# A change to a kernel

A Trainium2 kernel in raw Bass. Each change is traced through the code before it is run; then its result is given, and at the end why.

## The inputs

From the reference program:

~~~python
kernel_name = 'mk_seq_preln_d2_jaxref_r4_cd4da0'
~~~

The reference program's inputs, by name, type and shape:

~~~text
L0_attn_x: float32 [8, 1024, 256]
L0_attn_w_qkv: float32 [768, 256]
L0_attn_w_o: float32 [256, 256]
L0_attn_ln1_g: float32 [256]
L0_attn_ln1_b: float32 [256]
L0_attn_ln2_g: float32 [256]
L0_attn_ln2_b: float32 [256]
L0_attn_mlp_w1: float32 [1024, 256]
L0_attn_mlp_b1: float32 [1024]
L0_attn_mlp_w2: float32 [256, 1024]
L0_attn_mlp_b2: float32 [256]
L0_ffn_W_r: float32 [256, 256]
L0_ffn_W_k: float32 [256, 256]
L0_ffn_W_v: float32 [256, 256]
L0_ffn_mu_r: float32 [256]
L0_ffn_mu_k: float32 [256]
L1_attn_in_proj_w: float32 [1024, 256]
L1_attn_conv_w: float32 [512, 1, 4]
L1_attn_x_proj_w: float32 [96, 512]
L1_attn_dt_proj_w: float32 [512, 64]
L1_attn_dt_proj_b: float32 [512]
L1_attn_A_log: float32 [512, 16]
L1_attn_D: float32 [512]
L1_attn_out_proj_w: float32 [256, 512]
L1_ffn_Wr: float32 [256, 8]
L1_ffn_br: float32 [8]
L1_ffn_W1: float32 [8, 256, 1024]
L1_ffn_b1: float32 [8, 1024]
L1_ffn_W2: float32 [8, 1024, 256]
L1_ffn_b2: float32 [8, 256]
~~~

## The kernel

This version passes the check below. Parts that the changes do not touch are left out, as marked.

~~~python
from contextlib import ExitStack
import concourse.bass as bass
from concourse import mybir
ALU = mybir.AluOpType
ACT = mybir.ActivationFunctionType
AX = mybir.AxisListType
F32 = mybir.dt.float32
BF16 = mybir.dt.bfloat16
U32 = mybir.dt.uint32
P = 128
CREDIT = 4
class Sem:
    def __init__(self, nc, ctx, name, per=1, step=1):
        self.sem = ctx.enter_context(nc.semaphore(name))
        self.per, self.step = per, step
    def at(self, i, k=1):
        return self.sem, (CREDIT + i * self.per + k) * self.step
# ... lines 18 to 31 stand in the diff
}
ATT0 = 7
AFTER = ATT0 + 32 + LAG + 1
def uses_of(stage, step):
# ... lines 36 to 63 left out
    if stage == "middle":
# ... lines 65 to 68 left out
        if step < 12:
            return [(f"c{step - 8}", (0, 1, 6, 7)[step - 8])]
        if step == 12:
            return [("low", 2)]
        if step < 17:
# ... lines 74 to 85 stand in the diff
    if stage == "route":
        return [("pick", 4)]
    if stage == "expert":
        g, m = divmod(step, 10)
        return [(f"e{g}.{m}", 4 + m % 2)]
    return []
def weave(long, short, long_cost, short_cost):
    flat = [[(s, i, k) for s, i in run for k in range(len(STEPS[s]))] for run in (long, short)]
    order, spent, at = [], [0.0, 0.0], 0
# ... lines 95 to 116 left out
def build_block_stack(nc, d):
    BATCH, SEQ, D = d["x"].shape
    KD = D // P
    GT = 4
    G = GT * P
    GROUPS = SEQ // G
    HEADS, HD = 16, 16
    WINDOW = 128
    FF = d["mlp_w1T"].shape[1]
    KF = FF // P
    ED = d["out_wT"].shape[0]
    KE = ED // P
    NS = d["A_log"].shape[1]
    RANK = d["dt_wT"].shape[0]
    TAPS = d["conv_w"].shape[1]
    EXPERTS, _, MFF = d["W1"].shape
    KM = MFF // P
    EPS = 1e-5
# ... lines 135 to 144 stand in the diff
    for stage, i, step in order:
        for name, bank in uses_of(stage, step):
            uses[stage, i, name] = Use(bank, counted[bank], signalled[bank])
            counted[bank] += 1
            signalled[bank] += not (stage == "scan" and name[0] == "y")
    with ExitStack() as ctx:
        def sb(name, shape, dt=F32):
            return ctx.enter_context(nc.sbuf_tensor(name, shape, dt))
        banks = [ctx.enter_context(nc.psum_tensor(f"bank{i}", [P, 512], F32)) for i in range(8)]
        filled = [ctx.enter_context(nc.semaphore(f"filled{i}")) for i in range(8)]
        drained = [ctx.enter_context(nc.semaphore(f"drained{i}")) for i in range(8)]
        def free(u):
            return drained[u.bank], CREDIT + u.n
        def full(u):
            return filled[u.bank], CREDIT + u.f + 1
        def gone(u):
            return drained[u.bank], CREDIT + u.n + 1
# ... lines 162 to 170 left out
        w_dt = sb("w_dt", [RANK, ED])
        w_out = sb("w_out", [P, KE, D])
        w_route = sb("w_route", [P, KD, EXPERTS])
        b_route = sb("b_route", [1, EXPERTS])
# ... lines 175 to 181 stand in the diff
        band_first = sb("band_first", [P, 2, P])
        ones_row = sb("ones_row", [1, P])
        power = sb("power", [P, GT])
        col = {}
# ... lines 186 to 192 left out
        y = sb("y", [P, GT, D])
        z = sb("z", [P, GT, D])
        ao = z[:, :, :].rearrange("p t c -> p (t c)").rearrange("p (r a k t) -> p r a k t", r=2, a=2, k=KD)
        x1 = sb("x1", [P, GROUPS, GT, D])
# ... lines 197 to 203 stand in the diff
        rden_wide = sb("rden_wide", [P, D])
        aT = sb("aT", [P, KD, G])
# ... lines 206 to 212 left out
        diff = region_f[:, 4 * G:6 * G].rearrange("p (k t) -> p k t", k=KD)
        xp_tail = sb("xp_tail", [P, KE, TAPS - 1])
        zs = sb("zs", [P, KE, G])
        xc = sb("xc", [P, KE, G])
# ... lines 217 to 229 stand in the diff
        mean = sb("mean", [P, KD])
        scores = sb("scores", [1, 8])
        top = sb("top", [1, 8])
# ... lines 233 to 243 stand in the diff
        def sem(name, per=1, step=1):
            s = Sem(nc, ctx, name, per, step)
# ... lines 246 to 253 stand in the diff
        class Norm:
            def __init__(self, name, per):
                self.stats = sb(f"stats_{name}", [P, GT, 6])
                self.mean_var = sb(f"mean_var_{name}", [P, GT, 2])
# ... lines 258 to 276 left out
        tail_ready = sem("tail_ready")
        sp_in = sem("sp_in", 4)
# ... lines 279 to 292 stand in the diff
        pick_ready = sem("pick_ready")
        x_view = d["x"].rearrange("b (g t p) c -> (b g) p t c", g=GROUPS, p=P)
        out_view = d["out"].rearrange("b (g t p) c -> (b g) p t c", g=GROUPS, p=P)
        def flat(ap):
            return ap.rearrange("p t c -> p (t c)")
# ... lines 298 to 304 stand in the diff
                return probT[:, slot, :]
            if slot < 4:
                return x1[:, g, 2 * (slot - 2):2 * (slot - 2) + 2, :].rearrange("p t c -> p (t c)")
            return nT[:, slot - 4, 1:1 + G]
        def pe_transposes(e, src, u0, u1):
            for c, use in enumerate((u0, u1)):
                e.wait_ge(*free(use))
                for t in range(GT):
                    ins = e.transpose(banks[use.bank][:, t * P:(t + 1) * P], src[:, t, c * P:(c + 1) * P], ident[:, :])
                ins.then_inc(filled[use.bank], 1)
        def pe_product_T(e, use, lhsT, rhs, parts, rows=P):
            e.wait_ge(*free(use))
            for n in range(parts):
                ins = e.matmul(banks[use.bank][0:rows, :], lhsT(n), rhs(n), start=(n == 0), stop=(n == parts - 1))
            ins.then_inc(filled[use.bank], 1)
        def pe_product_rows(e, use, n, srcT, weight, parts, bias=None):
            e.wait_ge(*free(use))
# ... lines 322 to 332 left out
        def pe_front(e, i):
            g = i % GROUPS
            def use(name):
                return uses["front", i, name]
            def scores_of(n):
# ... lines 338 to 340 left out
                rows = slice(32 * q, 32 * q + 32)
# ... lines 342 to 349 left out
                ins.then_inc(filled[at.bank], 1)
            def turn(n):
                at = use(f"p{n}")
                e.wait_ge(*free(at))
# ... lines 354 to 358 left out
                ins.then_inc(filled[at.bank], 1)
            def values_of(last):
# ... lines 361 to 363 left out
                if k == 0:
                    e.wait_ge(*free(at))
                e.wait_ge(*gone(use(f"p{last}")))
                for m, (par, half) in enumerate(((0, 0), (0, 1), (1, 0), (1, 1))):
# ... lines 368 to 374 stand in the diff
                if p == PAIRS - 1:
                    e.wait_ge(*rden_wide_ready.at(i, c + 1))
# ... lines 377 to 379 left out
                    ins.then_inc(filled[at.bank], 1)
# ... lines 381 to 446 left out
        def pe_middle(e, i):
            def use(name):
                return uses["middle", i, name]
# ... lines 450 to 467 left out
            e.wait_ge(*gone(use("low")))
            for m in range(KE):
                pe_product_T(e, use(f"dt{m}"), lambda n: w_dt[:, m * P:(m + 1) * P], lambda n: dbc[0:RANK, :], 1)
                yield
# ... lines 472 to 507 stand in the diff
            yield
            yield
# ... lines 510 to 512 left out
        def pe_route(e, b):
            at = uses["route", b, "pick"]
            e.wait_ge(*mean_ready.at(b))
            e.wait_ge(*free(at))
            for k in range(KD):
                e.matmul(banks[at.bank][0:1, 0:EXPERTS], mean[:, k:k + 1], w_route[:, k, :], start=(k == 0), stop=False)
            e.matmul(banks[at.bank][0:1, 0:EXPERTS], ones_row[:, 0:1], b_route[:, :],
                     start=False, stop=True).then_inc(filled[at.bank], 1)
# ... lines 521 to 536 left out
        def act_transposed(e, pair, out, func=ACT.Copy, scale=None, bias=None):
# ... lines 538 to 546 left out
        def act_front(e, i):
            g = i % GROUPS
            def use(name):
                return uses["front", i, name]
# ... lines 551 to 611 left out
            for m in range(KD):
                at = use(f"rk{m}")
                e.wait_ge(*full(at))
                e.activation(aT[:, m, :], banks[at.bank][:, :], ACT.Relu).then_inc(drained[at.bank], 1)
            yield
            for n in range(GT // 2):
                at = use(f"rr{n}")
                e.wait_ge(*full(at))
                e.activation(tiles(z, n), banks[at.bank][:, :], ACT.Tanh, scale=0.5).then_inc(drained[at.bank], 1)
# ... lines 621 to 626 left out
        def act_middle(e, i):
            def use(name):
# ... lines 629 to 635 stand in the diff
                e.activation(zs[:, m, :], banks[at.bank][:, :], ACT.Silu).then_inc(drained[at.bank], 1)
                yield
            for m in range(KE):
                at = use(f"c{m}")
                e.wait_ge(*full(at))
                e.activation(xc[:, m, :], banks[at.bank][:, :], ACT.Silu).then_inc(drained[at.bank], 1)
# ... lines 642 to 649 stand in the diff
            e.wait_ge(*sp_in.at(i, 4))
            e.activation(delta[:, :, :], delta[:, :, :], ACT.Exp).then_inc(sp_exp.sem, 1)
            e.wait_ge(*sp_exp.at(i))
            for m in range(KE):
                e.activation(delta[:, m, :], delta[:, m, :], ACT.Ln, bias=1.0).then_inc(sp_ln.sem, 1)
            yield
# ... lines 656 to 683 stand in the diff
            g = i % GROUPS
            yield from range(4)
            if i > 1:
                e.wait_ge(*mean_sum.at(i // 2 - 1))
            for c in range(KD):
                at = uses["back", i, f"t5.{c}"]
                e.wait_ge(*full(at))
                e.activation(y4T[:, c, g * G:(g + 1) * G], banks[at.bank][:, :], ACT.Copy,
                             accum_out=sums[:, g, c:c + 1]).then_inc(drained[at.bank], 1)
# ... lines 693 to 695 left out
        def act_expert(e, b):
            e.wait_ge(*w_picked.at(b, 4))
            for g in range(GROUPS):
                for m in range(KM):
                    at = uses["expert", b, f"e{g}.{m}"]
                    e.wait_ge(*full(at))
                    e.activation(hT[:, m, :], banks[at.bank][:, :], ACT.Relu,
                                 bias=e_b1[:, m:m + 1]).then_inc(drained[at.bank], 1)
# ... lines 704 to 720 left out
        def dve_head(e, i):
# ... lines 722 to 731 left out
            if i:
                e.wait_ge(*full(uses["front", i - 1, "t4.1"]))
            if i > 1:
                e.wait_ge(*full(uses["back", i - 2, "t5.1"]))
            dve_apply(e, ln_h, i, 1, y, z)
            yield
        def dve_front(e, i):
            g = i % GROUPS
            def use(name):
                return uses["front", i, name]
# ... lines 742 to 745 left out
            for m in range(KD):
                at = use(f"k{m}")
                e.wait_ge(*full(at))
                e.tensor_copy(kT[:, m, WINDOW:WINDOW + G], banks[at.bank][:, :]).then_inc(drained[at.bank], 1)
                yield
            for n in range(GT // 2):
                at = use(f"v{n}")
# ... lines 753 to 759 stand in the diff
            for n in range(32 + LAG + 1):
                if n and n % PAIRS == 0 and n <= 32:
                    c = n // PAIRS - 1
# ... lines 763 to 766 left out
                if n < 32:
                    c, p = divmod(n, PAIRS)
                    at = use(f"s{n}")
                    e.wait_ge(*full(at))
                    if n >= RING:
                        e.wait_ge(*full(use(f"p{n - RING}")))
# ... lines 773 to 824 left out
            for n in range(GT // 2):
                at = use(f"rv{n}")
                e.wait_ge(*full(at))
                e.wait_ge(*gone(use(f"rr{n}")))
                e.scalar_tensor_tensor(out=tiles(z, n), in0=tiles(z, n), scalar=1.0, in1=banks[at.bank][:, :],
                                       op0=ALU.add, op1=ALU.mult).then_inc(drained[at.bank], 1)
            for n in range(GT // 2):
                xs = tiles(x1[:, g, :, :], n)
                e.wait_ge(*gone(use(f"rv{n}")))
                e.scalar_tensor_tensor(out=xs, in0=tiles(z, n), scalar=0.5, in1=xs,
                                       op0=ALU.mult, op1=ALU.add).then_inc(x2_ready.sem, 1)
# ... lines 836 to 842 left out
        def dve_middle(e, i):
            g = i % GROUPS
# ... lines 845 to 851 stand in the diff
                e.wait_ge(*tail_ready.at(i // 2))
                ins = e.tensor_copy(xpT[:, :, 0:TAPS - 1], xp_tail[:, :, :])
            ins.then_inc(xp_ready.sem, 1)
            for m in range(KE):
                at = use(f"x{m}")
                e.wait_ge(*full(at))
                e.tensor_copy(xpT[:, m, TAPS - 1:TAPS - 1 + G], banks[at.bank][:, :]).then_inc(drained[at.bank], 1)
                yield
            yield from range(9)
            for m in range(KE):
                at = use(f"dt{m}")
                e.wait_ge(*full(at))
                if i:
                    e.wait_ge(*full(uses["back", i - 1, "w1"]))
                e.tensor_scalar(delta[:, m, :], banks[at.bank][:, :], col["dt_b"][:, m:m + 1], 40.0,
                                ALU.add, ALU.min).then_inc(sp_in.sem, 1)
                yield
            yield
            for m in range(KE):
                at = use(f"dt{m}")
                e.wait_ge(*sp_ln.at(i, m + 1))
                e.scalar_tensor_tensor(out=delta[:, m, :], in0=banks[at.bank][:, :], scalar=col["dt_b"][:, m:m + 1],
                                       in1=delta[:, m, :], op0=ALU.add, op1=ALU.max).then_inc(drained[at.bank], 1)
            for m in range(KE):
                e.wait_ge(*gone(use(f"dt{m}")))
# ... lines 877 to 945 stand in the diff
            if i > 1:
                e.wait_ge(*out_stored.at(i // 2 - 1, 2))
            for n in range(GT // 2):
                at = uses["back", i, f"w{n}"]
                e.wait_ge(*full(at))
                e.tensor_tensor(tiles(x3[:, g, :, :], n), banks[at.bank][:, :], tiles(x1[:, g, :, :], n),
                                ALU.add).then_inc(drained[at.bank], 1)
# ... lines 953 to 957 left out
            e.wait_ge(*full(uses["front", min(i + 1, 2 * BATCH - 1), "t4.1"]))
# ... lines 959 to 978 left out
        def dve_expert(e, b):
            for g in range(GROUPS):
                yield from range(KM)
                for n in range(GT // 2):
# ... lines 983 to 985 left out
                    e.tensor_tensor(xs, banks[at.bank][:, :], xs, ALU.add).then_inc(drained[at.bank], 1)
                    yield
        def pool_rstd(e, ln, i, k):
            e.wait_ge(*ln.stat.at(i, 2 * k + 2))
            e.wait_ge(*ln.out.at(i, k))
            e.tensor_scalar(ln.rstd[:, :], ln.mean_var[:, :, 1], EPS, None, ALU.add).then_inc(ln.power.sem, 1)
# ... lines 992 to 1000 left out
        def pool_front(e, i):
            g = i % GROUPS
            def use(name):
                return uses["front", i, name]
# ... lines 1005 to 1014 stand in the diff
                if n > LAG and (n - LAG - 1) % PAIRS == PAIRS - 1:
                    c = (n - LAG - 1) // PAIRS
                    e.wait_ge(*gone(use(f"a{c}")))
                    e.tensor_tensor(aT[:, :, c * P:(c + 1) * P], ao[:, c % 2, 0, :, :], ao[:, c % 2, 1, :, :],
                                    ALU.mult).then_inc(aT_ready.sem, 1)
                if n and n % PAIRS == 0 and n <= 32:
                    c = n // PAIRS - 1
                    e.wait_ge(*rden_ready.at(i, c + 1))
                    if c:
                        e.wait_ge(*full(use(f"a{c - 1}")))
# ... lines 1025 to 1031 left out
            e.tensor_tensor(x1[:, g, :, :], x_in[:, :, :], y[:, :, :], ALU.add).then_inc(base_sum.sem, 1)
# ... lines 1033 to 1042 left out
            e.tensor_tensor(diff, nT[:, :, 1:1 + G], nT[:, :, 0:G], ALU.subtract).then_inc(diff_ready.sem, 1)
            yield
            for m in range(KD):
                e.wait_ge(*gone(use(f"rk{m}")))
                e.tensor_tensor(aT[:, m, :], aT[:, m, :], aT[:, m, :], ALU.mult).then_inc(k_sq.sem, 1)
# ... lines 1048 to 1054 left out
        def pool_middle(e, i):
            yield from range(11)
            if i % 2 == 0:
                for m in range(KE):
                    e.wait_ge(*gone(uses["middle", i, f"x{m}"]))
# ... lines 1060 to 1087 stand in the diff
            yield
            yield
            pool_rstd(e, ln_b, i, 0)
# ... lines 1091 to 1099 left out
        def sp_front(e, i):
            yield from range(AFTER + 2)
            if i + 1 < 2 * BATCH:
# ... lines 1103 to 1130 stand in the diff
        def sp_route(e, b):
            e.wait_ge(*pick_ready.at(b))
            pick = e.value_load(top_i[0:1, 0:1], min_val=0, max_val=EXPERTS - 1)
            e.wait_ge(*full(uses["front", min(2 * b + 2, 2 * BATCH - 1), "t4.1"]))
# ... lines 1135 to 1140 left out
            e.dma_start(e_b1[:, :], d["b1"][bass.ds(pick, 1)].rearrange("e p k -> (e p) k")).then_inc(w_picked.sem, 16)
            e.dma_start(e_b2[:, :], d["b2"][bass.ds(pick, 1)]).then_inc(w_picked.sem, 16)
# ... lines 1143 to 1157 left out
        WEIGHTS = (
# ... lines 1159 to 1165 left out
            (w_dt[:, :], d["dt_wT"]),
            (w_out[:, :, :], d["out_wT"].rearrange("(k p) n -> p k n", p=P)),
# ... lines 1168 to 1174 stand in the diff
        def run(e, head, front, middle, scan, back, route, expert):
            stages = {"head": head, "front": front, "middle": middle, "scan": scan, "back": back,
# ... lines 1177 to 1182 left out
            for (stage, i), rest in begun.items():
                assert next(rest, "end") == "end", (stage, i)
        def constants(e):
# ... lines 1186 to 1193 stand in the diff
            for s in sems:
                e.sem_inc(s.sem, CREDIT * s.step)
            for n in range(8):
                e.sem_inc(filled[n], CREDIT)
                e.sem_inc(drained[n], CREDIT)
# ... lines 1199 to 1204 stand in the diff
        @block.gpsimd
# ... lines 1206 to 1212 stand in the diff
            e.wait_ge(s_chain, 3)
            e.affine_select(out=ident[:, :], in_=ident[:, :], compare_op=ALU.not_equal, fill=1.0, base=0,
# ... lines 1215 to 1226 left out
        def _(e):
            e.memset(col["own"], 0.0).then_inc(s_dve, 1)
# ... lines 1229 to 1238 left out
            e.wait_ge(s_w, 16 * len(WEIGHTS))
            e.wait_ge(s_pool, 1)
# ... lines 1241 to 1255 stand in the diff
        def _(e):
            constants(e)
# ... lines 1258 to 1295 left out
~~~

## The check

Each version is built for the chip and then run in the instruction-level simulator with its race detector on. The run must end, and the outputs must be finite and agree with the reference within bounds. A version can fail by a data race, a semaphore race, a deadlock, NaN or inf, wrong values, a read of memory that it has not written, or a refusal by the build. The simulator fills memory that was never written with NaN and refuses most reads of bytes that still belong to an earlier tile.

## Change 1, to the kernel above

~~~diff
--- before.py
+++ after.py
@@ -18,14 +18,17 @@
 class Use:
     def __init__(self, bank, n, f):
         self.bank, self.n, self.f = bank, n, f
-ATT, LAG, RING, SUM_AT = 2.2, 2, 4, 3
+ATT, LAG, RING = 2.2, 2, 4
 QUAD = 4
+AHEAD, SUM_AT, GATE_AT = 4, 3, 4
+TILES = 64
+VECTOR_TILE = 3
 STEPS = {
     "head": [3] * 4,
     "front": [4] + [1] * 4 + [1.5] * 2 + [ATT] * (32 + LAG + 1)
     + [3, 3, 3, 4, 4, 4, 3.5, 3.5, 3, 4, 10, 2, 2, 3, 3, 3, 3],
     "middle": [1.7] * 8 + [3.4] * 4 + [4] + [1] * 4 + [4, 4],
-    "scan": [1.5] * (64 + 1 + SUM_AT),
+    "scan": [1.5] * (TILES + GATE_AT),
     "back": [3.5, 3.5, 3, 3, 3],
     "route": [10],
     "expert": ([1.7] * 8 + [7] * 2) * 2,
@@ -74,12 +77,13 @@
             return [(f"dt{step - 13}", (3, 0, 1, 6)[step - 13])]
         return []
     if stage == "scan":
-        out = [("b0", 4), ("b1", 5)] if step == 0 else []
-        if step % 2 == 0 and 0 < step < 64 and step // 2 + 1 < 32:
-            out.append((f"b{step // 2 + 1}", 4 + (step // 2 + 1) % 2))
-        if step >= 4 and step % 4 == SUM_AT and (step - SUM_AT) // 2 % 16 == 2:
-            half = (step - SUM_AT) // 32
-            out += [(f"y{half}.0", 6), (f"y{half}.1", 7)]
+        out = [("c", 7), ("b", 7)] if step == 0 else []
+        if step == 0:
+            out += [("d0", 4), ("d1", 5)]
+        elif step + 1 < TILES:
+            out.append((f"d{step + 1}", 4 + (step + 1) % 2))
+        if step >= 3 + SUM_AT and (step - 3 - SUM_AT) % 16 == 0 and step < TILES:
+            out.append((f"y{(step - 3 - SUM_AT) // 16}", 6))
         return out
     if stage == "back":
         return {0: [("w0", 4)], 1: [("w1", 5)], 4: [("t5.0", 4), ("t5.1", 5)]}.get(step, [])
@@ -135,10 +139,8 @@
     MASKED = -1e30
     QSCALE = float(HD) ** -0.5
     PAIRS = HEADS // 2
-    H = G // 2
-    CB = 4
-    STEPS_S = 4 * NS
-    assert WINDOW == P and SEQ % G == 0 and HD == 16 and GROUPS == 2 and STEPS_S == 64
+    EL = P // NS
+    assert WINDOW == P and SEQ % G == 0 and HD == 16 and GROUPS == 2 and ED // EL == TILES and KE * 16 == TILES
     order = schedule(BATCH)
     counted, signalled = [0] * 8, [0] * 8
     uses = {}
@@ -175,7 +177,10 @@
         vecs = sb("vecs", [P, 64])
         conv_w = sb("conv_w", [P, KE, TAPS])
         conv_diag = sb("conv_diag", [P, KE, TAPS, P])
-        a_neg = sb("a_neg", [P, KE, NS])
+        a_rep = sb("a_rep", [P, TILES])
+        pick_b = sb("pick_b", [RANK + 2 * NS, 2, NS, EL])
+        own_row = sb("own_row", [P, EL])
+        sum_n = sb("sum_n", [P, 4, 32])
         b2_rows = sb("b2_rows", [P, D])
         ident = sb("ident", [P, P])
         band = sb("band", [P, 2, P])
@@ -197,7 +202,7 @@
         nT = sb("nT", [P, KD, 1 + G])
         last_n = sb("last_n", [P, KD, 1])
         kT = sb("kT", [P, KD, WINDOW + G])
-        v_pad = sb("v_pad", [P, 1 + GT, PAIRS, 2, 2, HD])
+        v_pad = sb("v_pad", [P, 1 + GT, PAIRS, 3, HD])
         neg_max = sb("neg_max", [P, 2, HEADS])
         den = sb("den", [P, 2, HEADS])
         rden = sb("rden", [P, HEADS])
@@ -217,13 +222,13 @@
         dbc = sb("dbc", [RANK + 2 * NS, G])
         delta = sb("delta", [P, KE, G])
         u = sb("u", [P, KE, G])
-        state = sb("state", [P, NS, KE])
-        region_s = sb("region_s", [P, 4 * KE * H])
-        bx = region_s[:, 0:2 * KE * H].rearrange("p (r e t) -> p r e t", r=2, e=KE)
-        hc = region_s[:, 2 * KE * H:4 * KE * H].rearrange("p (r e t) -> p r e t", r=2, e=KE)
+        state = sb("state", [P, TILES])
+        region_s = sb("region_s", [P, 8 * G])
         xpT = region_s[:, 0:KE * (TAPS - 1 + G)].rearrange("p (e t) -> p e t", e=KE)
-        c_rows = sb("c_rows", [P, 2, CB, H])
-        decay = sb("decay", [P, RING, 2, H])
+        d_rows = sb("d_rows", [P, 6, G])
+        D_RING, U_RING = 6, 12
+        b_rows = sb("b_rows", [P, G])
+        c_rows = sb("c_rows", [P, G])
         x3 = sb("x3", [P, GROUPS, GT, D])
         y4T = sb("y4T", [P, KD, SEQ])
         sums = sb("sums", [P, GROUPS, KD])
@@ -233,11 +238,13 @@
         top_i = sb("top_i", [1, 8], U32)
         e_b1 = sb("e_b1", [P, KM])
         e_b2 = sb("e_b2", [1, D])
-        c_dram = nc.dram_tensor("c_rows_dram", (NS, G), F32, kind="Internal").ap()
+        delta_dram = nc.dram_tensor("delta_dram", (2, ED, G), F32, kind="Internal").ap()
+        u_dram = nc.dram_tensor("u_dram", (2, ED, G), F32, kind="Internal").ap()
         s_w = ctx.enter_context(nc.semaphore("weights_landed"))
         s_pool = ctx.enter_context(nc.semaphore("gpsimd_constants"))
         s_diag = ctx.enter_context(nc.semaphore("conv_diag_built"))
-        s_act = ctx.enter_context(nc.semaphore("a_neg_built"))
+        s_a = ctx.enter_context(nc.semaphore("a_log_landed"))
+        s_act = ctx.enter_context(nc.semaphore("a_rep_built"))
         s_chain = ctx.enter_context(nc.semaphore("constants_step"))
         s_dve = ctx.enter_context(nc.semaphore("vector_constants"))
         sems = []
@@ -246,8 +253,10 @@
             sems.append(s)
             return s
         x_landed = sem("x_landed", 1, 16)
-        c_stored = sem("c_stored", 1, 16)
-        c_landed = [sem(f"c_landed{n}", 4, 16) for n in range(2)]
+        d_stored = sem("delta_stored", KE, 16)
+        u_stored = sem("u_stored", KE, 16)
+        d_landed = [sem(f"delta_landed{n}", 0, 16) for n in range(D_RING)]
+        u_landed = [sem(f"u_landed{n}", 0, 16) for n in range(U_RING)]
         w_picked = sem("w_picked", 4, 16)
         w_back = sem("w_back", 2, 16)
         out_stored = sem("out_stored", 2, 16)
@@ -279,14 +288,13 @@
         sp_exp = sem("sp_exp")
         sp_ln = sem("sp_ln", 4)
         u_ready = sem("u_ready", 4)
-        bx_ready = sem("bx_ready", 32)
-        h_used = sem("h_used", 64)
-        decay_ready = sem("decay_ready", 64)
-        h_ready = sem("h_ready", 64)
-        hc_ready = sem("hc_ready", 32)
-        hc_used = sem("hc_used", 32)
-        state_ready = sem("state_ready", 48)
-        yg_ready = sem("yg_ready", 2)
+        bc_ready = sem("bc_ready")
+        bx_ready = sem("bx_ready", TILES - TILES // 4)
+        bx_own = sem("bx_own", TILES // 4)
+        hc_ready = sem("hc_ready", TILES)
+        summed = sem("summed", TILES // 4)
+        state_ready = sem("state_ready", TILES)
+        yg_ready = sem("yg_ready", KE)
         mean_sum = sem("mean_sum")
         mean_ready = sem("mean_ready")
         max_ready = sem("max_ready")
@@ -298,7 +306,27 @@
         def tiles(t, n):
             return flat(t[:, 2 * n:2 * n + 2, :])
         def states_kept(i, k):
-            return state_ready.sem, CREDIT + (i // 2) * 96 + (64 if i % 2 else 0) + (min(k, 32) if i % 2 else k)
+            return state_ready.sem, CREDIT + (i // 2) * TILES + (TILES if i % 2 else k)
+        def landed(sems_of_slots, i, k):
+            n = i * TILES + k
+            s = sems_of_slots[n % len(sems_of_slots)]
+            return s.sem, (CREDIT + n // len(sems_of_slots) + 1) * 16
+        def rows_of(i, k):
+            slot = (i * TILES + k) % U_RING
+            return region_s[:, slot * G:(slot + 1) * G] if slot < 8 else u[:, slot - 8, :]
+        def delta_of(i, k):
+            return d_rows[:, (i * TILES + k) % D_RING, :]
+        def place(k):
+            m, j = divmod(k, 16)
+            r, q = divmod(j, 4)
+            return m, q, r
+        def block_of(k):
+            m, q, r = place(k)
+            return 16 * m + 4 * q + r
+        def bx_done(i, k):
+            if k % 4 == VECTOR_TILE:
+                return bx_own.at(i, k // 4 + 1)
+            return bx_ready.at(i, k - k // 4 + 1)
         def turned(g, n):
             slot = n % TURNED
             if slot < 2:
@@ -368,7 +396,7 @@
                     for q in range(QUAD):
                         n = last - QUAD + 1 + q
                         ins = e.matmul(banks[at.bank][32 * q:32 * q + 32, k * P:(k + 1) * P],
-                                       v_pad[:, c + half, QUAD * k + q, par, :, :].rearrange("p b d -> p (b d)"),
+                                       v_pad[:, c + half, QUAD * k + q, par:par + 2, :].rearrange("p b d -> p (b d)"),
                                        turned(g, n)[:, (2 * par + half) * P:(2 * par + half + 1) * P],
                                        start=(m == 0), stop=(m == 3), skip_group_check=True)
                 ins.then_inc(values_done.sem, 1)
@@ -472,36 +500,34 @@
             yield
             yield
         def pe_scan(e, i):
-            def rows_b(r):
-                half, n = divmod(r, NS)
-                at = uses["scan", i, f"b{r}"]
-                pick = ident[0:RANK + 2 * NS, RANK + n:RANK + n + 1].broadcast_to([RANK + 2 * NS, P])
+            def use(name):
+                return uses["scan", i, name]
+            def rows_bc(name, j):
+                at = use(name)
                 e.wait_ge(*free(at))
-                e.matmul(banks[at.bank][:, 0:H], pick, dbc[:, half * H:(half + 1) * H],
+                e.matmul(banks[at.bank][:, :], pick_b[:, j, :, :].rearrange("k n e -> k (n e)"), dbc[:, :],
                          start=True, stop=True).then_inc(filled[at.bank], 1)
-            def sum_pair(half, n):
-                pairs = half * 8 + n // 2 + 1
-                e.wait_ge(*hc_ready.at(i, 2 * pairs))
-                for part in range(2):
-                    at = uses["scan", i, f"y{half}.{part}"]
-                    if n == 1:
-                        e.wait_ge(*free(at))
-                    e.matmul(banks[at.bank][:, :], ident[:, :], flat(hc[:, n // 2 % 2, 2 * part:2 * part + 2, :]),
-                             start=(n == 1), stop=(n == NS - 1)).then_inc(hc_used.sem, 1)
+            def sums(b):
+                m, _, r = place(4 * b)
+                at = use(f"y{m}")
+                if r == 0:
+                    e.wait_ge(*free(at))
+                e.wait_ge(*hc_ready.at(i, 4 * b + 4))
+                for q in range(4):
+                    ins = e.matmul(banks[at.bank][32 * q:32 * q + 32, :], sum_n[:, r, :], rows_of(i, 4 * b + q),
+                                   start=(r == 0), stop=(r == 3), skip_group_check=True)
+                ins.then_inc(summed.sem, 1)
             e.wait_ge(*gone(uses["middle", i, "low"]))
-            rows_b(0)
-            rows_b(1)
+            rows_bc("c", 1)
+            rows_bc("b", 0)
             for k in range(len(STEPS["scan"])):
-                if k < 64 and k % 2 == 0 and k and k // 2 + 1 < 2 * NS:
-                    rows_b(k // 2 + 1)
-                if k >= 4 and k % 4 == SUM_AT:
-                    pair = (k - SUM_AT) // 4 - 1
-                    sum_pair(pair // 8, 2 * (pair % 8) + 1)
+                if k >= 3 + SUM_AT and (k - 3 - SUM_AT) % 4 == 0 and k - SUM_AT < TILES:
+                    sums((k - 3 - SUM_AT) // 4)
                 yield
         def pe_back(e, i):
             def use(name):
                 return uses["back", i, name]
-            e.wait_ge(*yg_ready.at(i, 2))
+            e.wait_ge(*yg_ready.at(i, KE))
             for n in range(GT // 2):
                 pe_product_rows(e, use(f"w{n}"), n, lambda k, t: delta[:, k, t], lambda k: w_out[:, k, :], KE)
                 yield
@@ -629,7 +655,7 @@
                 return uses["middle", i, name]
             yield from range(4)
             if i:
-                e.wait_ge(*yg_ready.at(i - 1, 2))
+                e.wait_ge(*yg_ready.at(i - 1, KE))
             for m in range(KE):
                 at = use(f"z{m}")
                 e.wait_ge(*full(at))
@@ -642,8 +668,6 @@
                 yield
             at = use("low")
             e.wait_ge(*full(at))
-            if i:
-                e.wait_ge(*c_stored.at(i - 1))
             e.activation(dbc[:, :], banks[at.bank][0:RANK + 2 * NS, :], ACT.Copy).then_inc(drained[at.bank], 1)
             yield
             yield from range(3)
@@ -656,28 +680,38 @@
             yield
             yield
         def act_scan(e, i):
+            def use(name):
+                return uses["scan", i, name]
             def decays(k):
-                half, n, part = k // 32, k // 2 % NS, k % 2
-                e.wait_ge(*u_ready.at(i, 4))
-                if k > 3:
-                    e.wait_ge(*h_ready.at(i, k - 3))
-                for j in range(2):
-                    m = 2 * part + j
-                    ins = e.activation(decay[:, k % RING, j, :], delta[:, m, half * H:(half + 1) * H], ACT.Exp,
-                                       scale=a_neg[:, m, n:n + 1])
-                ins.then_inc(decay_ready.sem, 1)
+                at = use(f"d{k}")
+                e.wait_ge(*landed(d_landed, i, k))
+                e.wait_ge(*free(at))
+                j = block_of(k)
+                e.activation(banks[at.bank][:, :], delta_of(i, k), ACT.Exp,
+                             scale=a_rep[:, j:j + 1]).then_inc(filled[at.bank], 1)
             def keep_state(k):
-                half, n, part = k // 32, k // 2 % NS, k % 2
-                if i % 2 == 0 or half == 0:
-                    e.wait_ge(*h_ready.at(i, k + 1))
-                    e.activation(state[:, n, 2 * part:2 * part + 2], bx[:, k // 2 % 2, 2 * part:2 * part + 2, H - 1],
-                                 ACT.Copy).then_inc(state_ready.sem, 1)
+                if i % 2 == 0:
+                    e.wait_ge(*gone(use(f"d{k}")))
+                    e.activation(state[:, k:k + 1], rows_of(i, k)[:, G - 1:G], ACT.Copy).then_inc(state_ready.sem, 1)
+            if i == 0:
+                e.wait_ge(s_a, 16 * NS)
+                e.activation(a_rep[:, :], a_rep[:, :], ACT.Exp).then_inc(s_act, 1)
+                e.wait_ge(s_act, 1)
+                e.activation(a_rep[:, :], a_rep[:, :], ACT.Copy, scale=-1.0).then_inc(s_act, 1)
+                e.wait_ge(s_act, 2)
+            for name, rows in (("c", c_rows), ("b", b_rows)):
+                at = use(name)
+                e.wait_ge(*full(at))
+                if i:
+                    e.wait_ge(*hc_ready.at(i - 1, TILES))
+                ins = e.activation(rows[:, :], banks[at.bank][:, :], ACT.Copy)
+                ins.then_inc(drained[at.bank] if name == "c" else bc_ready.sem, 1)
             decays(0)
             decays(1)
             for k in range(len(STEPS["scan"])):
-                if k + 2 < 64:
-                    decays(k + 2)
-                if 0 < k <= 64:
+                if k and k + 1 < TILES:
+                    decays(k + 1)
+                if 0 < k <= TILES:
                     keep_state(k - 1)
                 yield
         def act_back(e, i):
@@ -753,7 +787,7 @@
                 e.wait_ge(*full(at))
                 for par in range(2):
                     ins = e.tensor_copy(
-                        v_pad[:, 1 + 2 * n:3 + 2 * n, :, par, par, :],
+                        v_pad[:, 1 + 2 * n:3 + 2 * n, :, 2 * par, :],
                         banks[at.bank][:, :].rearrange("p (t a b d) -> p t a b d", t=2, b=2, d=HD)[:, :, :, par, :])
                 ins.then_inc(drained[at.bank], 1)
                 yield
@@ -845,7 +879,7 @@
             def use(name):
                 return uses["middle", i, name]
             if i:
-                e.wait_ge(*hc_used.at(i - 1, 32))
+                e.wait_ge(*summed.at(i - 1, TILES // 4))
             if g == 0:
                 ins = e.memset(xpT[:, :, 0:TAPS - 1], 0.0)
             else:
@@ -877,69 +911,41 @@
                 e.tensor_tensor(u[:, m, :], delta[:, m, :], xc[:, m, :], ALU.mult).then_inc(u_ready.sem, 1)
             yield
         def dve_scan(e, i):
-            def place(k):
-                return k // 32, k // 2 % NS, k % 2
+            def use(name):
+                return uses["scan", i, name]
             def times_b(k):
-                half, n, part = place(k)
-                es, ts = slice(2 * part, 2 * part + 2), slice(half * H, (half + 1) * H)
-                at = uses["scan", i, f"b{k // 2}"]
-                e.wait_ge(*full(at))
-                e.wait_ge(*u_ready.at(i, 4))
-                if k == 0 and i % 2 == 0:
-                    e.wait_ge(*tail_ready.at(i // 2))
-                if k > 3:
-                    e.wait_ge(*h_used.at(i, k - 3))
-                    e.wait_ge(*states_kept(i, k - 3))
-                if n % 2 and k >= 6:
-                    e.wait_ge(*hc_ready.at(i, 2 * ((k // 2 - 1) // 2)))
-                ins = e.tensor_tensor(
-                    bx[:, k // 2 % 2, es, :], u[:, es, ts],
-                    banks[at.bank][:, 0:H].rearrange("p (o t) -> p o t", o=1).broadcast_to([P, 2, H]), ALU.mult)
-                if part:
-                    ins.then_inc(drained[at.bank], 1)
-                else:
-                    ins.then_inc(bx_ready.sem, 1)
+                at, rows = use("b"), rows_of(i, k)
+                e.wait_ge(*full(at))
+                e.wait_ge(*landed(u_landed, i, k))
+                ins = e.tensor_tensor(rows, rows, banks[at.bank][:, :], ALU.mult)
+                ins.then_inc(bx_own.sem, 1)
+                if k + 4 >= TILES:
+                    e.wait_ge(*bx_own.at(i, TILES // 4))
+                    e.wait_ge(*bc_ready.at(i))
+                    e.sem_inc(drained[at.bank], 1)
             def run_h(k):
-                half, n, part = place(k)
-                first = i % 2 == 0 and half == 0
-                e.wait_ge(*decay_ready.at(i, k + 1))
-                if part == 0:
-                    e.wait_ge(*bx_ready.at(i, k // 2 + 1))
-                else:
-                    e.wait_ge(*gone(uses["scan", i, f"b{k // 2}"]))
-                if not first:
-                    if half:
-                        e.wait_ge(*states_kept(i, k - 31))
-                    else:
-                        e.wait_ge(*states_kept(i - 1, k + 33))
-                for j in range(2):
-                    m = 2 * part + j
-                    ins = e.tensor_tensor_scan(
-                        bx[:, k // 2 % 2, m, :], decay[:, k % RING, j, :], bx[:, k // 2 % 2, m, :],
-                        0.0 if first else state[:, n, m:m + 1], ALU.mult, ALU.add)
-                ins.then_inc(h_ready.sem, 1)
-            def gate(half):
-                ts = slice(half * H, (half + 1) * H)
-                e.wait_ge(*hc_used.at(i, 16 * half + 16))
-                for m in range(KE):
-                    at, j = uses["scan", i, f"y{half}.{m // 2}"], m % 2
-                    ins = e.scalar_tensor_tensor(
-                        out=xc[:, m, ts], in0=xc[:, m, ts], scalar=col["D"][:, m:m + 1],
-                        in1=banks[at.bank][:, j * H:(j + 1) * H], op0=ALU.mult, op1=ALU.add)
-                    if j:
-                        ins.then_inc(drained[at.bank], 1)
-                e.wait_ge(*gone(uses["scan", i, f"y{half}.0"]))
-                e.wait_ge(*gone(uses["scan", i, f"y{half}.1"]))
-                e.wait_ge(*decay_ready.at(i, 64 if half else 36))
-                e.tensor_tensor(delta[:, :, ts], xc[:, :, ts], zs[:, :, ts], ALU.mult).then_inc(yg_ready.sem, 1)
-            times_b(0)
+                at, rows = use(f"d{k}"), rows_of(i, k)
+                e.wait_ge(*full(at))
+                e.wait_ge(*bx_done(i, k))
+                if i % 2:
+                    e.wait_ge(*states_kept(i - 1, k + 1))
+                e.tensor_tensor_scan(rows, banks[at.bank][:, :], rows, state[:, k:k + 1] if i % 2 else 0.0,
+                                     ALU.mult, ALU.add).then_inc(drained[at.bank], 1)
+            def gate(m):
+                at = use(f"y{m}")
+                e.wait_ge(*summed.at(i, 4 * m + 4))
+                e.scalar_tensor_tensor(out=xc[:, m, :], in0=xc[:, m, :], scalar=col["D"][:, m:m + 1],
+                                       in1=banks[at.bank][:, :], op0=ALU.mult, op1=ALU.add).then_inc(drained[at.bank], 1)
+                e.wait_ge(*gone(at))
+                e.wait_ge(*d_stored.at(i, m + 1))
+                e.tensor_tensor(delta[:, m, :], xc[:, m, :], zs[:, m, :], ALU.mult).then_inc(yg_ready.sem, 1)
             for k in range(len(STEPS["scan"])):
-                if k < 64:
-                    if k + 1 < 64:
-                        times_b(k + 1)
+                if k + 1 < TILES and (k + 1) % 4 == VECTOR_TILE:
+                    times_b(k + 1)
+                if k < TILES:
                     run_h(k)
-                if k > 4 and k % 32 == SUM_AT:
-                    gate(k // 32 - 1)
+                if k >= 15 + GATE_AT and (k - 15 - GATE_AT) % 16 == 0:
+                    gate((k - 15 - GATE_AT) // 16)
                 yield
         def dve_back(e, i):
             g = i % GROUPS
@@ -1005,10 +1011,10 @@
             e.wait_ge(*full(use("t1.0")))
             if g == 0:
                 e.memset(kT[:, :, 0:WINDOW], 0.0)
-                ins = e.memset(v_pad[:, 0, :, :, :, :], 0.0)
+                ins = e.memset(v_pad[:, 0, :, :, :], 0.0)
             else:
                 e.tensor_copy(kT[:, :, 0:WINDOW], kT[:, :, G:G + WINDOW])
-                ins = e.tensor_copy(v_pad[:, 0, :, :, :, :], v_pad[:, GT, :, :, :, :])
+                ins = e.tensor_copy(v_pad[:, 0, :, :, :], v_pad[:, GT, :, :, :])
             ins.then_inc(carry_in.sem, 1)
             yield from range(7)
             for n in range(32 + LAG + 1):
@@ -1060,28 +1066,24 @@
                 e.tensor_copy(xp_tail[:, :, :], xpT[:, :, G:G + TAPS - 1]).then_inc(tail_ready.sem, 1)
             yield from range(8)
         def pool_scan(e, i):
+            def times_b(k):
+                if k % 4 != VECTOR_TILE:
+                    rows = rows_of(i, k)
+                    e.wait_ge(*landed(u_landed, i, k))
+                    e.tensor_tensor(rows, rows, b_rows[:, :], ALU.mult).then_inc(bx_ready.sem, 1)
             def times_c(k):
-                n, part, r = k // 2 % NS, k % 2, k // 2
-                es = slice(2 * part, 2 * part + 2)
-                pair = k // 4
-                e.wait_ge(*h_ready.at(i, k + 1))
-                e.wait_ge(*c_landed[r // CB % 2].at(i, r // CB // 2 + 1))
-                if n % 2:
+                rows = rows_of(i, k)
+                e.wait_ge(*gone(uses["scan", i, f"d{k}"]))
+                if i % 2 == 0:
                     e.wait_ge(*states_kept(i, k + 1))
-                elif pair > 1:
-                    e.wait_ge(*hc_used.at(i, 2 * (pair - 1)))
-                e.tensor_tensor(
-                    bx[:, 1, es, :] if n % 2 else hc[:, n // 2 % 2, es, :], bx[:, r % 2, es, :],
-                    c_rows[:, r // CB % 2, r % CB:r % CB + 1, :].broadcast_to([P, 2, H]),
-                    ALU.mult).then_inc(h_used.sem, 1)
-                if n % 2 and part:
-                    e.wait_ge(*h_used.at(i, k + 1))
-                    for q in range(2):
-                        es = slice(2 * q, 2 * q + 2)
-                        e.tensor_tensor(hc[:, n // 2 % 2, es, :], hc[:, n // 2 % 2, es, :], bx[:, 1, es, :],
-                                        ALU.add).then_inc(hc_ready.sem, 1)
+                e.tensor_tensor(rows, rows, c_rows[:, :], ALU.mult).then_inc(hc_ready.sem, 1)
+            e.wait_ge(*bc_ready.at(i))
+            times_b(0)
+            times_b(1)
             for k in range(len(STEPS["scan"])):
-                if 0 < k <= 64:
+                if k + 2 < TILES:
+                    times_b(k + 2)
+                if 0 < k <= TILES:
                     times_c(k - 1)
                 yield
         def pool_back(e, i):
@@ -1103,28 +1105,39 @@
                 e.wait_ge(*base_sum.at(i))
                 e.dma_start(x_in[:, :, :], x_view[i + 1]).then_inc(x_landed.sem, 16)
             yield from range(15)
-        def load_c(e, i, block):
-            half, n0 = divmod(block, NS // CB)
-            if block > 1:
-                e.wait_ge(*h_used.at(i, 8 * (block - 1)))
-            elif i:
-                e.wait_ge(*h_used.at(i - 1, 64))
-            e.dma_start(c_rows[:, block % 2, :, :], c_dram[n0 * CB:(n0 + 1) * CB, half * H:(half + 1) * H].rearrange(
-                "(o n) t -> o n t", o=1).broadcast_to([P, CB, H])).then_inc(c_landed[block % 2].sem, 16)
         def sp_middle(e, i):
-            yield from range(12)
-            e.wait_ge(*gone(uses["middle", i, "low"]))
-            if i:
-                e.wait_ge(*c_landed[1].at(i - 1, 4))
-                e.wait_ge(*c_landed[0].at(i - 1, 4))
-            e.dma_start(c_dram, dbc[RANK + NS:RANK + 2 * NS, :]).then_inc(c_stored.sem, 16)
-            e.wait_ge(*c_stored.at(i))
-            load_c(e, i, 0)
-            yield from range(7)
+            yield from range(18)
+            for m in range(KE):
+                e.wait_ge(*gone(uses["middle", i, f"dt{m}"]))
+                e.dma_start(delta_dram[i % 2, m * P:(m + 1) * P, :], delta[:, m, :]).then_inc(d_stored.sem, 16)
+            for m in range(KE):
+                e.wait_ge(*u_ready.at(i, m + 1))
+                e.dma_start(u_dram[i % 2, m * P:(m + 1) * P, :], u[:, m, :]).then_inc(u_stored.sem, 16)
+            yield
         def sp_scan(e, i):
+            def load(k):
+                m, rows = place(k)[0], slice(EL * block_of(k), EL * block_of(k) + EL)
+                if k % 16 == 0:
+                    e.wait_ge(*d_stored.at(i, m + 1))
+                if k >= D_RING:
+                    e.wait_ge(*full(uses["scan", i, f"d{k - D_RING}"]))
+                e.dma_start(delta_of(i, k), delta_dram[i % 2, rows, :].rearrange(
+                    "(o e) t -> o e t", o=1).broadcast_to([NS, EL, G])).then_inc(
+                        d_landed[(i * TILES + k) % D_RING].sem, 16)
+                if k == 0:
+                    e.wait_ge(*u_stored.at(i, KE))
+                    if i % 2 == 0:
+                        e.wait_ge(*tail_ready.at(i // 2))
+                if k >= U_RING:
+                    e.wait_ge(*summed.at(i, (k - U_RING) // 4 + 1))
+                e.dma_start(rows_of(i, k), u_dram[i % 2, rows, :].rearrange(
+                    "(o e) t -> o e t", o=1).broadcast_to([NS, EL, G])).then_inc(
+                        u_landed[(i * TILES + k) % U_RING].sem, 16)
+            for k in range(AHEAD):
+                load(k)
             for k in range(len(STEPS["scan"])):
-                if k % (2 * CB) == 0 and k // (2 * CB) + 1 < 2 * NS // CB:
-                    load_c(e, i, k // (2 * CB) + 1)
+                if k + AHEAD < TILES:
+                    load(k + AHEAD)
                 yield
         def sp_back(e, i):
             yield from range(5)
@@ -1168,7 +1181,6 @@
             (w_route[:, :, :], d["Wr"].rearrange("(k p) n -> p k n", p=P)),
             (b_route[:, :], d["br"]),
             (conv_w[:, :, :], d["conv_w"].rearrange("(k p) n -> p k n", p=P)),
-            (a_neg[:, :, :], d["A_log"].rearrange("(k p) n -> p k n", p=P)),
             (b2_rows[:, :], d["mlp_b2"].broadcast_to([P, D])),
         ) + MLP_WEIGHTS + tuple((col[n], d[n]) for n in (
             "ln1_g", "ln1_b", "ln2_g", "ln2_b", "mlp_b1", "mu_r", "mu_k", "dt_b", "D"))
@@ -1186,8 +1198,7 @@
             e.wait_ge(s_w, 16 * len(WEIGHTS))
             e.wait_ge(s_pool, 1)
             e.wait_ge(s_dve, 3)
-            e.wait_ge(s_diag, 1)
-            e.wait_ge(s_act, 2)
+            e.wait_ge(s_diag, 3)
         block = ctx.enter_context(nc.Block())
         @block.sync
         def _(e):
@@ -1199,6 +1210,9 @@
             for dst, src in WEIGHTS:
                 e.dma_start(dst, src).then_inc(s_w, 16)
             e.dma_start(x_in[:, :, :], x_view[0]).then_inc(x_landed.sem, 16)
+            for n in range(NS):
+                e.dma_start(a_rep[EL * n:EL * n + EL, :], d["A_log"][:, n:n + 1].rearrange("(j e) o -> e (j o)", e=EL),
+                            allow_slow_non_contiguous=True).then_inc(s_a, 16)
             constants(e)
             run(e, sp_head, sp_front, sp_middle, sp_scan, sp_back, sp_route, sp_expert)
             e.wait_ge(*out_stored.at(BATCH - 1, 2))
@@ -1206,7 +1220,7 @@
         def _(e):
             e.memset(ident[:, :], 0.0).then_inc(s_chain, 1)
             e.memset(band[:, :, :], 0.0).then_inc(s_chain, 1)
-            e.memset(v_pad[:, :, :, :, :, :], 0.0)
+            e.memset(v_pad[:, :, :, :, :], 0.0)
             e.memset(ones_row[:, :], 1.0)
             e.memset(power[:, :], -0.5)
             e.memset(kT[:, :, :], 0.0).then_inc(s_chain, 1)
@@ -1241,15 +1255,20 @@
             for m in range(KE):
                 for k in range(TAPS):
                     ins = e.tensor_scalar(conv_diag[:, m, k, :], ident[:, :], conv_w[:, m, k:k + 1], None, ALU.mult)
+            for j in range(2):
+                at = RANK + j * NS
+                e.tensor_copy(pick_b[:, j, :, :], ident[0:RANK + 2 * NS, at:at + NS].rearrange(
+                    "k (n o) -> k n o", o=1).broadcast_to([RANK + 2 * NS, NS, EL]))
+            e.memset(sum_n[:, :, :], 0.0).then_inc(s_diag, 1)
+            e.tensor_reduce(own_row[:, :], ident[:, :].rearrange("p (n e) -> p e n", e=EL), AX.X, ALU.add).then_inc(s_diag, 1)
+            e.wait_ge(s_diag, 2)
+            for r in range(4):
+                ins = e.tensor_copy(sum_n[:, r, EL * r:EL * r + EL], own_row[:, :])
             ins.then_inc(s_diag, 1)
             constants(e)
             run(e, dve_head, dve_front, dve_middle, dve_scan, dve_back, dve_route, dve_expert)
         @block.scalar
         def _(e):
-            e.wait_ge(s_w, 16 * len(WEIGHTS))
-            e.activation(a_neg[:, :, :], a_neg[:, :, :], ACT.Exp).then_inc(s_act, 1)
-            e.wait_ge(s_act, 1)
-            e.activation(a_neg[:, :, :], a_neg[:, :, :], ACT.Copy, scale=-1.0).then_inc(s_act, 1)
             constants(e)
             run(e, act_head, act_front, act_middle, act_scan, act_back, act_route, act_expert)
         @block.tensor
~~~

### Trace

1. The diff in order.
- Step constants: TILES=64, AHEAD=4, SUM_AT=3, GATE_AT=4. The scan has 68 steps.
- `uses_of`: c and b on bank 7, d{k} on banks 4/5, y{m} on bank 6.
- Buffers: a_rep, pick_b, own_row, sum_n, three-slot v_pad, state, region_s, d_rows, b_rows, c_rows, and DRAM copies of delta and u.
- Semaphores: s_a, d_stored, u_stored, d_landed[6], u_landed[12], bc_ready, bx_own, summed.
- Helpers `landed`, `rows_of`, `place`, `block_of`; then the PE, ACT, DVE, Pool and SP scan bodies.
- Middle-stage waits, SP stores, and the constants with s_diag now 3.

2. Space per partition. region_s stays 16 KiB. c_rows falls from 8 to 2 KiB and decay (8 KiB) goes. d_rows (12 KiB) and b_rows (2 KiB) arrive, so those balance. pick_b and sum_n add 1.5 KiB, while v_pad loses 2.5 KiB. There is no growth.

3. Does the three-slot v_pad give the same operand? `par:par+2` with par=0 takes slots 0,1 (value, zero). With par=1 it takes slots 1,2 (zero, value). The copy writes slot `2 * par`, the memset zeroes all slots, and slot 1 is never written otherwise. Both are 32 contiguous columns. Closed.

4. Tile mapping. EL=128/16=8, so partition p = 8n+e.
- k=0: m,q,r = 0,0,0, block 0.
- k=5: j=5, r=1, q=1, block 5, channels 40..47. `sums(1)` puts it at output rows 32q+8r = 40.
- k=63: m=3, r=3, q=3, block 63.
- `sum_n[p, r, 8r+e']` is own_row, which is 1 where p mod 8 = e'.
- a_rep[8n+e, j] is A_log[8j+e, n], read with `j = block_of(k)`.
- pick_b gives row RANK+j*NS+n on partition 8n+e.
The values agree.

5. Accumulation in bank 6: four quadrant outputs, each with start at r=0 and stop at r=3. The Trainium skill's PSUM page says `first_mm` clears only the written quadrants, so open groups in separate quadrants do not disturb one another. y{m} is claimed at step 6+16m. `gate(m)` at 19+16m waits `summed.at(i, 4*m+4)`, issued at PE step 18+16m. The next y waits on free. Closed.

6. Constants. DVE increments s_diag at the sum_n memset, the reduce, and the last copy, which makes 3. It waits for 2 before reading own_row. pick_b and conv_diag precede the last increment on the same engine. ACT waits for s_a at 256, the full total of 16 DMAs, before reading a_rep, and for s_act between the two activations. Written before read.

7. Can ACT's copy of b and DVE's `times_b` meet in bank 7? `times_b(3)` comes at DVE step 2, after `run_h(1)`, whose wait `bx_done(i, 1)` needs Pool's `times_b(1)`, which is behind bc_ready. The DVE wait blocks its queue, so ACT is done. The final `sem_inc(drained...)` at k=63 follows waits for bx_own 16 and bc_ready. Closed.

8. Banks 4/5. ACT `decays(2)` at step 1 needs d0 drained by `run_h(0)`. `decays(63)` at step 62 needs d61 drained at DVE step 61. Counts of bx_done: k=0→1, k=2→3, k=4→4, k=62→48; own tile k=63→16. They match 48 and 16.

9. Ring of rows. Load k≥12 waits `summed` at (k-12)//4+1: k=12→1, k=63→13, covering tile 51 in block 12. Each wait names an earlier PE step (SP step 8 needs PE step 6), so no cycle appears. Slots 8..11 lie in u, and the u loads follow u_stored at its full count of four. xpT is covered by u_ready behind u_stored and by tail_ready. The next middle waits `summed.at(i - 1, 16)`. Lines giving the front stage's banks are left out.

10. d_rows slots: load k≥6 waits full(d{k-6}), so slot k mod 6 has been read and its previous DMA has landed. Hence d_landed has one transfer in flight per semaphore. u_landed likewise. States: run_h in odd i waits `states_kept(i - 1, k + 1)`, and Pool in even i waits the same before overwriting rows. Closed.

11. d_stored. `sp_middle` runs `e.wait_ge(*gone(...dt{m}))`, then `dma_start(delta_dram...).then_inc(d_stored.sem, 16)` for m=0..3. Is store m complete before store m+1 is issued? The gone wait concerns DVE's write of delta only; nothing on SP waits for d_stored in that loop. So four DMAs can be in flight on one semaphore. For i=0 the base is 64 and the total 128.

12. Who waits at a part count? `load(0)` has `if k % 16 == 0: e.wait_ge(*d_stored.at(i, m + 1))`, which is 80 at k=0, 96 at k=16, 112 at k=32. The value 80 can be made of increments from stores 0, 1, 2 and 3 mixed. The u stores come between but use u_stored and wait only on u_ready. The Trainium skill's DMA page states that completion is not FIFO per issuing engine, and that with two DMAs in flight on one semaphore a wait for the first's count can pass before the first has fully landed. So 80 does not prove rows 0..127 of delta_dram are written, yet the DMA following it reads rows 0..7.

13. Does a later wait close it? `u_stored.at(i, KE)` comes after the delta load at k=0, and it counts other DMAs. `gate(0)` uses the same part count before overwriting delta[:, 0, :], so store 0's source has the same weak guard. By contrast u_stored, w_picked and s_a are waited on at full totals, and the landing semaphores are split per slot. Only d_stored is waited on in the middle of a group.

14. Other removed waits: dbc's c_stored wait went with c_dram. dbc's readers are now PE's c and b products, finished before bc_ready, so the low copy of i+1 is behind them.

15. Weighing: arithmetic, ring counts and banks hold. The one open fault is d_stored at 80, 96 and 112 with up to four transfers in flight, met first at `load(0)` of scan 0. A wait that different increments can satisfy is forecast to be reported as a semaphore race. The remaining doubt is whether the detector treats stores from one queue as finishing in order.

Verdict before the run: it fails with a semaphore race (chance of passing: 36 in 100).

### Result

The version failed with a semaphore race.

~~~text
SemaphoreRace: SP (I-195) waits for semaphore $124 delta_stored >= 80, which can be met by SP (I-179) (incremented it to 80) and also by SP (I-185) (incremented it to 128): on hardware the wait may pass after either.
~~~

## Trying a fix

Steps 11 to 13 found this. SP (I-195) is `load(0)` waiting for 80; SP (I-179) and SP (I-185) are the first and fourth delta stores, reaching 80 and 128. The repair needs the group total before any load or `gate` overwrite relies on a store.

~~~diff
--- before.py
+++ after.py
@@ -938,5 +938,5 @@
                                        in1=banks[at.bank][:, :], op0=ALU.mult, op1=ALU.add).then_inc(drained[at.bank], 1)
                 e.wait_ge(*gone(at))
-                e.wait_ge(*d_stored.at(i, m + 1))
+                e.wait_ge(*d_stored.at(i, KE))
                 e.tensor_tensor(delta[:, m, :], xc[:, m, :], zs[:, m, :], ALU.mult).then_inc(yg_ready.sem, 1)
             for k in range(len(STEPS["scan"])):
@@ -1117,7 +1117,7 @@
         def sp_scan(e, i):
             def load(k):
-                m, rows = place(k)[0], slice(EL * block_of(k), EL * block_of(k) + EL)
-                if k % 16 == 0:
-                    e.wait_ge(*d_stored.at(i, m + 1))
+                rows = slice(EL * block_of(k), EL * block_of(k) + EL)
+                if k == 0:
+                    e.wait_ge(*d_stored.at(i, KE))
                 if k >= D_RING:
                     e.wait_ge(*full(uses["scan", i, f"d{k - D_RING}"]))
~~~

For scan 0 both waits now ask for 128, which needs all four stores complete. The next group's stores follow the next middle's `dt` drains, which follow every `gate` of this scan, so no later increment can stand in. Counts and space do not change, and the stores wait on nothing later, so no cycle appears. The remaining risk is a second fault hidden behind this one, in the landing rings or in the bank order of left-out lines. Chance of passing: 76 in 100.

The patched version passed the check.

The run confirms that waiting for the group's total in `load(0)` and `gate` clears the race; the patched version was not run on a chip. It cures the fault: the waits at 80, 96 and 112 are gone. It gives up the overlap of the first delta load of a scan with stores 1 to 3; that scan's first u load already waited for every u store. No run tested the `gate` hunk alone.

## Why change 1 failed

The deciding rule is on the Trainium skill's DMA page: the engines of a DMA finish independently, so with several DMAs in flight on one semaphore a count below the group's full total does not show that a given one has landed. Before the change `c_stored` had one store per stage, and SP waited `c_stored.at(i)` right behind it. By that page a chip is exposed too: `load(0)` could read stale `delta_dram` rows. That was not run.

The trace in hindsight. The forecast was right. Steps 11 and 12 decided it. Step 3 is false in "slot 1 is never written otherwise": `pool_front` also writes slot 1 of its first block, by memset or by copy of `v_pad[:, GT, :, :, :]`, with zeros each time. Step 10 is false in "slot k mod 6": the code has `(i * TILES + k) % D_RING`, slot 4 for i=1, k=0. Step 14 is false in "dbc's readers are now PE's c and b products": the dt products read `dbc[0:RANK, :]` as well. Step 13's "Only d_stored" rests partly on left-out lines. Its "same weak guard" is too strong for a chip: `gate(0)` also follows, through the u loads, SP's wait for `u_stored` at its full count, and by the DMA page those strongly ordered increments land after each engine's earlier delta writes. The waits at 96 and 112 in step 15 stand behind that same wait on SP, so by that page a chip is exposed at `load(0)` alone. The result settles step 15's doubt: the checker does not take SP's stores as finishing in order. The patched version's pass shows that no second fault lay behind this one for the check.

To carry over. Where a change issues several DMAs on one semaphore that can be in flight together, check each wait on that semaphore: one below the group's full total does not show that a particular transfer has landed.
